# A change to a kernel

A Trainium2 kernel in raw Bass. Each change is traced through the code before it is run; then its result is given, and at the end why.

## The inputs

From the reference program:

~~~python
kernel_name = 'mk_decoder_postln_d2_seqx_r8_f2d658'
~~~

The reference program's inputs, by name, type and shape:

~~~text
x: float32 [4, 256, 256]
ctx_512: float32 [4, 256, 64]
L0_attn_slope_rate: float32 [16, 1, 1]
L0_attn_W_qkvu: float32 [1024, 256]
L0_attn_W_out: float32 [256, 256]
L0_xattn_W_k: float32 [64, 64]
L0_xattn_b_k: float32 [64]
L0_xattn_ln_gamma: float32 [256]
L0_xattn_ln_beta: float32 [256]
L0_ffn_W_router: float32 [256, 8]
L0_ffn_W_gate: float32 [256, 688]
L0_ffn_W_up: float32 [256, 688]
L0_ffn_W_down: float32 [688, 256]
L0_ffn_sA_gate: float32 [256, 8]
L0_ffn_sB_gate: float32 [8, 688]
L0_ffn_sA_up: float32 [256, 8]
L0_ffn_sB_up: float32 [8, 688]
L0_ffn_sA_down: float32 [688, 8]
L0_ffn_sB_down: float32 [8, 256]
L0_ffn_A_gate: float32 [8, 256, 8]
L0_ffn_B_gate: float32 [8, 8, 688]
L0_ffn_A_up: float32 [8, 256, 8]
L0_ffn_B_up: float32 [8, 8, 688]
L0_ffn_A_down: float32 [8, 688, 8]
L0_ffn_B_down: float32 [8, 8, 256]
L0_ffn_expert_bias: float32 [8]
L1_attn_w_norm: float32 [256]
L1_attn_W_in: float32 [256, 1024]
L1_attn_conv_w: float32 [4, 512]
L1_attn_conv_b: float32 [512]
L1_attn_W_xp: float32 [512, 160]
L1_attn_W_dt: float32 [128, 512]
L1_attn_b_dt: float32 [512]
L1_attn_A_log: float32 [512, 16]
L1_attn_D: float32 [512]
L1_attn_W_out: float32 [512, 256]
L1_ffn_router_w: float32 [16, 256]
L1_ffn_w_gate: float32 [16, 256, 176]
L1_ffn_w_up: float32 [16, 256, 176]
L1_ffn_w_down: float32 [16, 176, 256]
L1_ffn_sh_gate: float32 [256, 704]
L1_ffn_sh_up: float32 [256, 704]
L1_ffn_sh_down: float32 [704, 256]
L1_ffn_sh_gate_w: float32 [256, 1]
~~~

## The kernel

This version passes the check below. Parts that the changes do not touch are left out, as marked.

~~~python
from contextlib import ExitStack
import concourse.bass as bass
from concourse import mybir
F32 = mybir.dt.float32
BF16 = mybir.dt.bfloat16
ALU = mybir.AluOpType
ACT = mybir.ActivationFunctionType
AX_X = mybir.AxisListType.X
P = 128
B, S, D = 4, 256, 256
TT, KT = S // P, D // P
H0, HD0 = 16, 16
CD = 64
E0, RANK, DFF = 8, 8, 688
E0S = E0 + 1
LR = E0S * RANK
MT0 = -(-DFF // P)
DI, NS, DTR, NCONV = 512, 16, 128, 4
DT = DI // P
NK = NS // 2
NSTEP = 2 * NK
HQ, HKV, HD1 = 32, 8, 8
HG = HQ // HKV
E1, TOP1, IE, ISH = 16, 4, 176, 704
MTE = E1 * IE // P
MTS = -(-ISH // P)
MT1 = MTE + MTS
MW_RING = 5
NEG = -1e30
HW = 48
C_IDENT, C_DIST, C_CAUSAL, C_HEADMASK, C_PARTID, C_END = 0, 128, 384, 640, 648, 680
V_WN, V_CW, V_CB, V_BDT, V_D, V_ALOG, V_BK, V_BCS, V_END = 0, 2, 18, 22, 26, 30, 94, 95, 96
R_GAMMA, R_BETA, R_BK, R_EB, R_SLOPE, R_END = 0, 256, 512, 576, 584, 600
PAIRS = [f"at{i}" for i in range(H0 // 2)]
FFN_G = [f"fg{m}" for m in range(MT0)]
STEPS = [f"s{n}" for n in range(NSTEP)]
BMAX = [f"bm{i}" for i in range(HQ // 2)]
BG = [f"bg{g}{c}" for g in range(HKV) for c in "ab"]
BE = [f"be{m}" for m in range(MT1)]
FRONT = (["load", "qkv"] + PAIRS + ["oa", "ob", "xa", "xb", "xc", "xd", "fa1", "fa2", "fa3"] + FFN_G +
         ["fd1", "fd2", "fd3", "m1", "m2", "m3", "m4", "m5", "d1", "d2", "d3", "d4"] + STEPS + ["u1", "u2"])
BACK = ["bq1", "bq2", "bq3"] + BMAX + BG + ["ba1", "ba2", "br1", "br2", "br3"] + BE + ["bout"]
AFTER = {"load": 2, "qkv": 1, "at0": 1, "at1": 1, "at2": 2, "at3": 2, "at5": 3, "at6": 2, "at7": 3, "oa": 2, "ob":
         2, "xa": 1, "xb": 2, "xc": 4, "xd": 3, "fa1": 1, "fa2": 1, "fa3": 2, "fg0": 1, "fg1": 1, "fg2": 1, "fg3":
         1, "fg4": 1, "fg5": 2, "fd1": 1, "fd2": 1, "fd3": 1, "m1": 1, "m2": 2, "m5": 2, "d1": 1, "d2": 2, "d3": 2,
         "d4": 1, "s0": 1, "s1": 1, "s2": 1, "s3": 1, "s4": 1, "s5": 1, "s6": 1, "s7": 1, "s8": 1, "s9": 1, "s11":
         2, "s15": 1}
AFTER_PE = {"load": 2, "qkv": 1, "at0": 1, "at1": 2, "at2": 2, "at3": 1, "at5": 3, "at6": 2, "at7": 3, "oa": 2,
            "ob": 2, "xa": 1, "xb": 2, "xc": 4, "xd": 3, "fa1": 2, "fa3": 2, "fg0": 1, "fg1": 1, "fg2": 1, "fg3": 1,
            "fg4": 1, "fg5": 2, "fd1": 1, "fd2": 1, "fd3": 1, "m1": 1, "m2": 2, "m5": 2, "d1": 1, "d2": 2, "d3": 2,
            "d4": 1, "s0": 1, "s1": 1, "s2": 1, "s3": 1, "s4": 1, "s5": 1, "s6": 1, "s7": 1, "s8": 1, "s9": 1,
            "s10": 1, "s11": 1, "s15": 1}
AFTER_DVE = {"load": 2, "qkv": 1, "at0": 1, "at1": 1, "at2": 2, "at3": 2, "at5": 3, "at6": 2, "at7": 3, "oa": 2,
             "ob": 2, "xa": 1, "xb": 2, "xc": 4, "xd": 3, "fa1": 1, "fa2": 1, "fa3": 2, "fg0": 1, "fg1": 1, "fg2":
             1, "fg3": 1, "fg4": 1, "fg5": 2, "fd1": 1, "fd2": 1, "fd3": 1, "m1": 1, "m2": 2, "m5": 2, "d1": 1,
             "d2": 2, "d3": 2, "d4": 1, "s0": 1, "s1": 1, "s2": 1, "s3": 1, "s4": 1, "s5": 1, "s6": 1, "s7": 1,
             "s8": 1, "s9": 1, "s11": 2, "s15": 1}
def merged(after):
    assert sum(after.values()) == len(BACK)
    back, out = iter(BACK), []
    for ph in FRONT:
        out += [("F", ph)] + [("B", next(back)) for _ in range(after.get(ph, 0))]
    return out
class Steps:
    def __init__(self, sem, known, ahead):
        self.sem, self.known, self.ahead = sem, known, ahead
        self.number, self.count, self.seen = {}, 0, 0
        self.total = known["total"] if known else 1
        self.base = self.total * ahead
    def begin(self):
        if self.count:
            assert self.count == self.seen or not self.seen
            self.seen = self.count
        self.count = 0
    def step(self, name=None):
        self.count += 1
        if name is not None:
            self.number[name] = self.count
        return self.sem
    def at(self, name, b):
        number = self.known["number"][name] if self.known else 1
        return self.sem, b * self.total + (number + self.base)
    def last(self, b):
        return self.sem, b * self.total + (self.count + self.base)
    def end(self, b):
        return self.sem, b * self.total + (self.total + self.base)
def build(nc, ins, out, known):
    ctx = ExitStack()
    with ctx:
        def sb(name, shape, dt=F32):
            return ctx.enter_context(nc.sbuf_tensor(name, shape, dt))
        def sem(name):
            return ctx.enter_context(nc.semaphore(name))
        FA = E0 + 2 * LR
        FDN = D + LR
# ... lines 96 to 120 left out
        ident_bf = sb("ident_bf", [P, P], BF16)
# ... lines 122 to 138 left out
        xa = sb("xa", [P, TT, D])
        xb = sb("xb", [P, TT, D])
# ... lines 141 to 162 left out
        A_RING = 6
# ... lines 164 to 179 left out
        CW = S + NCONV - 1
        xc = arena[:, 4608:4608 + DT * CW].rearrange("p (d n) -> p d n", d=DT)
        acc = arena[:, 5664:6688]
        th_c = arena[:, 6688:7712]
# ... lines 184 to 190 left out
        yz = arena[:, 8192:9216].rearrange("p (d n) -> p d n", d=DT)
        dtr, bct, bcr = arena[:, 9216:9472], arena[0:32, 9472:9728], arena[0:32, 9728:9984]
        bcm = arena[0:32, 9984:10112].bitcast(BF16)
        x4 = sb("x4", [P, TT, D])
        x5 = sb("x5", [P, TT, D])
        xq = sb("xq", [P, TT, D])
        c_tok = sb("c_tok", [P, TT, CD])
        kr = sb("kr", [P, TT, CD])
        v32 = sb("v32", [P, TT, HKV, 32])
        big = sb("big", [P, 4096], BF16)
        q_sl = big[:, 0:4096].rearrange("p (t h n) -> p (t h) n", t=TT, h=HQ)
        q_tr = big[:, 0:4096].rearrange("p (t h n) -> p t h n", t=TT, h=HQ // 2)
        k_tok = sb("k_tok", [P, TT, HKV, P], BF16)
        k_sl = k_tok[:, :, :, :].rearrange("p t g (v w) -> p (t g) v w", v=2)
        probs = big[:, :].bitcast(F32).rearrange("p (r n) -> p r n", r=4)
        q_t = sb("q_t", [P, HQ // 2, S], BF16)
        k_t = sb("k_t", [P, HKV, S], BF16)
        ao = q_t[:, :, :].rearrange("p h t -> p (h t)").bitcast(F32).rearrange("p (g t) -> p g t", g=HKV)
        nmx = sb("nmx", [P, TT, 2, HQ // 2])
        nmb = sb("nmb", [P, TT, HQ], BF16)
        nm_t = sb("nm_t", [HQ, S], BF16)
        rec = sb("rec", [P, 4, 16])
        st6b = sb("st6b", [P, TT, 6])
        mvb = sb("mvb", [P, TT, 2])
        veb = sb("veb", [P, TT])
        rsb = sb("rsb", [P, TT])
        smb = sb("smb", [P, 16])
        lg1 = sb("lg1", [P, TT, E1 + 1])
        pr1 = sb("pr1", [P, TT, E1 + 8])
        rp1 = sb("rp1", [P, TT, E1 + 8])
        v81 = sb("v81", [P, TT, 8])
        tr1 = sb("tr1", [P, TT, 8])
        cb = sb("cb", [P, TT, 32])
        cbr = sb("cbr", [P, TT, 32])
        cp = sb("cp", [P, TT, 96], BF16)
        c_t = sb("c_t", [P, S], BF16)
        crs = ao[:, 0:4, :].rearrange("p (r m) n -> p r m n", r=2)
        thg, hraw = ao[:, 4:6, :], ao[:, 6:8, :]
        spare = sb("spare", [P, (KT + 3) * S])
        x5t = spare[:, 0:KT * S].rearrange("p (k t) -> p k t", k=KT)
        hid1 = spare[:, KT * S:(KT + 3) * S].rearrange("p (r t) -> p r t", r=3)
        F = [ctx.enter_context(nc.psum_tensor(f"F{i}", [P, 512], F32)) for i in range(4)]
        K = [ctx.enter_context(nc.psum_tensor(f"B{i}", [P, 512], F32)) for i in range(4)]
        def two(bank):
            return bank[:, :].rearrange("p (t n) -> p t n", t=2)
        def halfword(bank):
            return bank[:, :].bitcast(BF16)
        names = ["pe_front", "act_front", "dve_front", "pool_front", "pe_back", "act_back", "dve_back", "pool_back"]
        steps = {n: Steps(sem(n), known.get(n), n.endswith("back")) for n in names}
        pf, af, df, gf, pb, ab, db, gb = (steps[n] for n in names)
        consts_in = sem("consts_in")
        weights_in = sem("weights_in")
        l0_in, f_in = sem("l0_in"), sem("f_in")
        x_in = sem("x_in")
        c_in = sem("c_in")
        mw_in = [sem(f"mw_in{i}") for i in range(MW_RING)]
        nm_in = sem("nm_in")
        out_done = sem("out_done")
        init = sem("init")
        expand_filled = sem("expand_filled")
        init_v = sem("init_v")
        init_a = sem("init_a")
        N_INIT, N_INIT_V, N_INIT_A = 14, 6, 17
        ORDER, ORDER_PE, ORDER_DVE = merged(AFTER), merged(AFTER_PE), merged(AFTER_DVE)
        block = ctx.enter_context(nc.Block())
        def run(eng, front, back, begin_f, begin_b, order):
            def fresh():
                for n in begin_f + begin_b:
                    n.begin()
            for ph in FRONT:
                front(0, ph)
            with eng.Fori(1, B) as b:
                fresh()
                for stream, ph in order:
                    (front if stream == "F" else back)(b if stream == "F" else b - 1, ph)
            fresh()
            for ph in BACK:
                back(B - 1, ph)
            fresh()
        def head(n):
            q, j = divmod(n, 4)
            return 8 * (q // 2) + 2 * j + q % 2
        def later(b):
            return not (isinstance(b, int) and b == 0)
        @block.sync
        def _(sp):
            sp.dma_start(arena[:, 0:C_END], ins["consts"]).then_inc(consts_in, 16)
            sp.dma_start(rows[:, :], ins["rows"]).then_inc(consts_in, 16)
            sp.dma_start(vec[:, :], ins["vec"]).then_inc(consts_in, 16)
            sp.dma_start(wk[:, :], ins["wk"]).then_inc(consts_in, 16)
            def load(b):
                row = bass.ds(b, 1)
                sp.dma_start(w_l0, ins["w_l0"]).then_inc(l0_in, 16)
                sp.dma_start(x_tok[:, :, :], ins["x_tok"][row].rearrange("o p t n -> p (o t) n")).then_inc(x_in, 16)
                sp.dma_start(x_t[:, :, :], ins["x_t"][row].rearrange("o p t n -> p (o t) n")).then_inc(x_in, 16)
                sp.dma_start(ctx_t[:, :], ins["ctx_t"][row].rearrange("o p n -> (o p) n")).then_inc(x_in, 16)
            def front(b, ph):
                if ph == "ob":
                    sp.wait_ge(*pf.at("wo", b))
                    sp.dma_start(w_f, ins["w_f"]).then_inc(f_in, 16)
                    if later(b):
                        sp.wait_ge(*gf.at("k_split", b - 1))
                    sp.dma_start(c_tok[:, :, :], ins["c_tok"][bass.ds(b, 1)].rearrange("o p t n -> p (o t) n"))\
                        .then_inc(c_in, 16)
                if ph == "m5" and not (isinstance(b, int) and b == B - 1):
                    sp.wait_ge(*pf.at("down", b))
                    sp.wait_ge(*df.at("x_tok_read", b))
                    load(b + 1)
            def back(b, ph):
                if ph == "bq1":
                    sp.wait_ge(*pb.at(f"down{MT1 - 1}", b - 1))
                    for m in range(MW_RING):
                        sp.dma_start(mw[:, m, :], ins["w_moe"][m]).then_inc(mw_in[m], 16)
                if ph == "bg0a":
                    sp.wait_ge(*ab.at("nm_t", b))
                    for v in range(2):
                        sp.dma_start(q_t[64 * v + HW:64 * v + HW + 1, :, :], nm_t[HQ // 2 * v:HQ // 2 * v + HQ // 2, :])\
                            .then_inc(nm_in, 16)
                if ph in BE and BE.index(ph) + MW_RING < MT1:
                    m = BE.index(ph)
                    sp.wait_ge(*pb.at(f"down{m}", b))
                    sp.dma_start(mw[:, m % MW_RING, :], ins["w_moe"][m + MW_RING])\
                        .then_inc(mw_in[m % MW_RING], 16)
                if ph == "bout":
                    sp.wait_ge(*db.at("y", b))
                    sp.dma_start(out[bass.ds(b, 1)].rearrange("o (t p) n -> p (o t) n", p=P), x5[:, :, :])\
                        .then_inc(out_done, 16)
            load(0)
            sp.dma_start(w_lb[:, :], ins["w_lb"]).then_inc(weights_in, 16)
            sp.dma_start(w_m[:, :], ins["w_m"]).then_inc(weights_in, 16)
            sp.dma_start(wr1[:, :, :], ins["wr1"]).then_inc(weights_in, 16)
            for ph in FRONT:
                front(0, ph)
            with sp.Fori(1, B - 1) as b:
                for stream, ph in ORDER:
                    (front if stream == "F" else back)(b if stream == "F" else b - 1, ph)
            for stream, ph in ORDER:
                (front if stream == "F" else back)(B - 1 if stream == "F" else B - 2, ph)
            for ph in BACK:
                back(B - 1, ph)
            sp.wait_ge(out_done, 16 * B)
        @block.gpsimd
        def _(pool):
# ... lines 334 to 350 left out
            for i, s_ in enumerate((pb, gb, db, ab)):
                g.memset(x4[:, 0, i:i + 1], 0.0).then_inc(s_.sem, s_.total)
            def fill_expand():
                g.memset(expand[:, :], 0.5).then_inc(expand_filled, 1)
# ... lines 355 to 367 left out
            def settle():
                g.tensor_tensor(idle_g[:, :], ones[:, :], ones[:, :], ALU.mult).then_inc(gf.step(), 1)
            def rsqrt(dst, src, wait, steps_, name):
                pool.wait_ge(*wait)
                g.tensor_tensor(dst[:, :], src[:, :], minus_half[:, :], ALU.pow).then_inc(steps_.step(name), 1)
# ... lines 373 to 385 left out
            def front(b, ph):
# ... lines 387 to 409 left out
                if ph == "m2":
# ... lines 411 to 413 left out
                    settle()
                    g.memset(q_sl[:, :, HW:], 0.0).then_inc(gf.step("zero_q"), 1)
                    g.tensor_copy(v32[:, :, :, 0:HD1], c_tok[:, :, :].rearrange("p t (g d) -> p t g d", d=HD1))\
                        .then_inc(gf.step("v32"), 1)
# ... lines 418 to 421 left out
                    def slot(j):
                        return k_sl[:, :, :, 8 * j:8 * j + 8]
# ... lines 424 to 455 left out
        def _(act):
# ... lines 457 to 460 left out
            for h in range(H0):
                a.activation(decay[:, h, :], arena[:, C_DIST:C_DIST + S], ACT.Exp,
                             scale=rows[:, R_SLOPE + h:R_SLOPE + h + 1]).then_inc(init_a, 1)
            def copy(dst, src, steps_, name, **kw):
                a.activation(dst, src, ACT.Copy, **kw).then_inc(steps_.step(name), 1)
            def front(b, ph):
# ... lines 467 to 500 left out
                if ph == "xd":
                    act.wait_ge(*df.at("nmx", b))
                    for t in range(TT):
                        a.activation(ee[:, t, :], en[:, t, :], ACT.Exp, bias=small[:, t:t + 1],
# ... lines 505 to 538 left out
                if ph in ("m4", "m5"):
                    i = ("m4", "m5").index(ph)
                    act.wait_ge(*df.at(f"conv{i}", b))
                    half = slice(512 * i, 512 * i + 512)
                    a.activation(th_u[:, half], acc[:, half], ACT.Tanh, scale=0.5).then_inc(af.step(f"th_u{i}"), 1)
                if ph == "m4":
                    for i in range(2):
# ... lines 546 to 551 left out
                if ph == "d2":
# ... lines 553 to 559 left out
                    act.wait_ge(*pf.at("bct", b))
                    copy(bct[:, :], F[2][0:32, 0:S], af, "bct", scale=vec[0:32, V_BCS:V_BCS + 1])
                    act.wait_ge(*af.last(b))
                    a.activation(e1, e1, ACT.Exp, scale=-1.0).then_inc(af.step("e1"), 1)
# ... lines 564 to 568 left out
                if ph == "d4":
# ... lines 570 to 572 left out
                    for bank in F[0:2]:
                        a.activation(two(bank)[:, :, 0:1].rearrange("p t o -> p (t o)"), minus_half[:, :], ACT.Copy,
                                     scale=0.0).then_inc(af.step(), 1)
                    act.wait_ge(*df.at("delta", b))
                    scan_decay(b, 0)
                if ph in STEPS[:-1]:
                    scan_decay(b, STEPS.index(ph) + 1)
            def scan_decay(b, n):
                dp, k = divmod(n, NK)
                for i in range(2):
                    if n >= 1:
                        act.wait_ge(*df.at(f"scan{n - 1}_{i}", b))
                    d = 2 * dp + i
                    for s in range(2):
                        j = d * NS + 2 * k + s
                        ins_ = a.activation(two(F[i])[:, s, 1:S], delta[:, d, 1:S], ACT.Exp, scale=a_neg[:, j:j + 1])
                    ins_.then_inc(af.step(f"dA{n}_{i}"), 1)
            def replicate(b, k):
                act.wait_ge(*pf.at(f"rep{k}", b))
                copy(b_rep[:, k, :], F[(k + 1) % 4][:, :], af, f"rep{k}")
            def back(b, ph):
                if ph == "bq1":
                    act.wait_ge(*pb.at("kt0", b))
                    copy(k_t[:, 0:4, :].rearrange("p g t -> p (g t)"), halfword(K[0]), ab, "kt0")
                if ph == "bq2":
                    act.wait_ge(*gf.at("zero_q", b))
                    act.wait_ge(*df.at("x4", b))
                    xf = x4[:, :, :].rearrange("p t (h d) -> p (t h) d", d=HD1)
                    qf = xq[:, :, :].rearrange("p t (h d) -> p (t h) d", d=HD1)
                    copy(q_sl[:, :, 0:8], xf, ab, "qh")
                    act.wait_ge(*db.at("qr", b))
                    copy(q_sl[:, :, 16:24], qf, ab, "qm")
                    act.wait_ge(*db.at("qr2", b))
                    copy(q_sl[:, :, 40:48], qf, ab, "ql")
                if ph == "bq3":
                    for i in (0, 2):
                        act.wait_ge(*pb.at(f"qt{i}", b))
                        copy(q_t[:, 4 * i:4 * i + 4, :].rearrange("p h t -> p (h t)"), halfword(K[i]), ab, f"qt{i}")
                if ph in BG:
                    gi, half = divmod(BG.index(ph), 2)
                    if gi == 0 and half == 0:
                        act.wait_ge(*pb.at("nm_t", b))
                        copy(nm_t[:, :], halfword(K[2])[0:HQ, 0:S], ab, "nm_t")
                    for j in (2 * half, 2 * half + 1):
                        m = 4 * gi + j
                        act.wait_ge(*pb.at(f"sT{m}", b))
                        if gi >= 1:
                            act.wait_ge(*pb.at(f"av{gi - 1}" if half else f"avh{gi - 1}", b))
                        a.activation(probs[:, m % 4, :], K[m % 2][:, :], ACT.Exp).then_inc(ab.step(f"p{m}"), 1)
                if ph == "br1":
                    act.wait_ge(*pb.at("x5t", b))
                    copy(x5t[:, :, :], two(K[0]), ab, "x5t")
                if ph == "br2":
                    act.wait_ge(*pb.at("lg", b))
                    copy(lg1[:, :, :], two(K[1])[:, :, 0:E1 + 1], ab, "lg1")
                    act.wait_ge(*db.at("nm1", b))
                    for t in range(TT):
                        a.activation(pr1[:, t, 0:E1], lg1[:, t, 0:E1], ACT.Exp, bias=smb[:, t:t + 1],
                                     accum_out=smb[:, 2 + t:3 + t]).then_inc(ab.step(f"pr{t}"), 1)
                    a.activation(smb[:, 4:6], lg1[:, :, E1:E1 + 1].rearrange("p t o -> p (t o)"), ACT.Tanh, scale=0.5)\
                        .then_inc(ab.step("tsg"), 1)
                if ph == "br3":
                    act.wait_ge(*pb.at("c_t", b))
                    copy(c_t[0:96, :], halfword(K[2])[0:96, 0:S], ab, "c_t")
                if ph in BE:
                    m = BE.index(ph)
                    p = m // 2
                    act.wait_ge(*pb.at(f"gu{m}", b))
# ... lines 641 to 644 left out
                    if m % 2 == 0:
                        act.wait_ge(*pb.at(f"cr{p}", b))
                        if p >= 2:
                            act.wait_ge(*gb.at(f"hid{2 * p - 3}", b))
                        copy(crs[:, p % 2, :, :], two(K[2]), ab, f"cr{p}")
            run(act, front, back, [af], [ab], ORDER)
        @block.tensor
        def _(pe):
            t_ = nc.tensor
            def mm(dst, lhsT, rhs, start, stop):
                return t_.matmul(dst, lhsT, rhs, start=start, stop=stop, skip_group_check=True)
            def turn(bank, src, steps_, name):
                for k in range(KT):
                    for t in range(TT):
                        last = t_.transpose(bank[:, k * S + t * P:k * S + t * P + P], src[:, t, k * P:k * P + P],
                                            ident[:, :])
                last.then_inc(steps_.step(name), 1)
            def project(bank, w, cols, src, steps_, name):
                for i, c in enumerate(cols):
                    for k in range(KT):
                        last = mm(bank[:, i * S:i * S + S], w[:, k, c:c + P], src[:, k, :], k == 0, k == KT - 1)
                last.then_inc(steps_.step(name), 1)
            def linear_av(b, q):
                f, par = q // 2, q % 2
                for s in range(TT):
                    for j in range(4):
                        r = (4 * q + j) % A_RING
                        w = att[:, r, 0:S] if s == 0 else att[:, r, S:S + P]
                        last = t_.matmul(F[3][32 * j:32 * j + 32, f * S + s * P:f * S + S],
                                         vz[:, s, 8 * f + 2 * j + par, :], w,
                                         start=(par == 0 and s == 0), stop=(par == 1 and s == 1),
                                         skip_group_check=True)
                last.then_inc(pf.step(f"av{q}"), 1)
            def spread(bank, j, name):
                for s in range(2):
                    last = mm(bank[:, s * S:s * S + S], pick[:, j + s:j + s + 1].to_broadcast([P, P]), bcp[:, :],
                              True, True)
                last.then_inc(pf.step(name), 1)
            def replicate(b, k):
                if k == 0:
                    pe.wait_ge(*df.at("bcp", b))
                    pe.wait_ge(*af.at("bct", b))
                if k >= 4:
                    pe.wait_ge(*af.at(f"rep{k - 4}", b))
                spread(F[(k + 1) % 4], 2 * k, f"rep{k}")
            def spread_c(b, n):
                if n == 0:
                    pe.wait_ge(*af.at("rep5", b))
                else:
                    pe.wait_ge(*df.at(f"hc{n - 1}", b))
                spread(F[2], NS + 2 * (n % NK), f"c{n}")
            def gate_up(m):
                for u, w in enumerate((wgate, wup)):
                    for k in range(KT):
                        mm(F[3 * (m % 2)][:, u * S:u * S + S], w[:, k, m * P:m * P + P], xt[:, k, :],
                           k == 0 and u == 0, False)
            def down0(m):
                for t in range(TT):
                    last = mm(F[1 + t][:, 0:FDN], hid0[:, m, t * P:t * P + P], wdown[:, m, :],
                              m == 0, m == MT0 - 1)
                return last
            def sum_states(b, n):
                dp, k = divmod(n, NK)
                if n == 0:
                    pe.wait_ge(*af.at(f"rep{NK - 1}", b))
                if n == NK:
                    pe.wait_ge(*df.at("y_read0", b))
                pe.wait_ge(*df.at(f"hc{n}", b))
                for i in range(2):
                    for s in range(2):
                        last = mm(F[3][:, i * S:i * S + S], ident[:, :], hb[:, n % 4, i, s * S:s * S + S],
                                  k == 0 and i == 0 and s == 0, k == NK - 1 and s == 1)
                last.then_inc(pf.step(f"y{n}"), 1)
            def scan_out(b, i):
                pe.wait_ge(*df.at(f"yz{i}", b))
                for d in (2 * i, 2 * i + 1):
                    for t in range(TT):
                        last = mm(F[0][:, t * D:t * D + D], yz[:, d, t * P:t * P + P], wmo[:, d, :],
                                  d == 0 and t == 0, d == DT - 1)
                return last
            def front(b, ph):
# ... lines 726 to 765 left out
                if ph == "oa":
# ... lines 767 to 774 left out
                    last.then_inc(pf.step("kv_tok"), 1)
                    mm(F[1][0:CD, 0:S], wk[:, :], ctx_t[:, :], True, True).then_inc(pf.step("kv_t"), 1)
                if ph == "ob":
                    pe.wait_ge(*df.at("kv", b))
# ... lines 779 to 884 left out
                if ph in STEPS:
                    n = STEPS.index(ph)
                    spread_c(b, n)
                    if n >= 1:
# ... lines 889 to 897 left out
            def attend(b, g, t):
                if t == 0 and g >= 2:
                    pe.wait_ge(*db.at(f"ao{g - 2}", b))
                for j in range(4):
                    i, v = divmod(j, 2)
                    m = 4 * g + 2 * t + v
                    pe.wait_ge(*ab.at(f"p{m}", b))
                    last = t_.matmul(K[2 + g % 2][32 * j:32 * j + 32, 0:S], v32[:, t, g, :],
                                     probs[:, m % 4, i * S:i * S + S], start=(t == 0), stop=(t == TT - 1),
                                     skip_group_check=True)
                last.then_inc(pb.step(f"av{g}" if t == TT - 1 else f"avh{g}"), 1)
            def expert_down(b, m):
                pe.wait_ge(*gb.at(f"hid{m}", b))
                for t in range(TT):
                    last = mm(K[3][:, t * D:t * D + D], hid1[:, m % 3, t * P:t * P + P],
                              mw[:, m % MW_RING, 2 * D:3 * D],
                              m == 0 and t == 0, m == MT1 - 1)
                last.then_inc(pb.step(f"down{m}"), 1)
            def back(b, ph):
                if ph in ("bq1", "bq3"):
                    if ph == "bq1":
                        pe.wait_ge(*db.end(b - 1))
                        pe.wait_ge(*gf.at("k_split", b))
                    else:
                        pe.wait_ge(*db.at("qsl", b))
                        pe.wait_ge(*ab.at("ql", b))
                    name, src, banks = ("kt", k_tok, 2) if ph == "bq1" else ("qt", q_tr, 4)
                    for i in range(banks):
                        hw = halfword(K[i])
                        for h in range(4):
                            for t in range(TT):
                                last = t_.transpose(hw[:, h * S + t * P:h * S + t * P + P],
                                                    src[:, t, 4 * i + h, :], ident_bf[:, :])
                        last.then_inc(pb.step(f"{name}{i}"), 1)
                if ph in BMAX:
                    n = BMAX.index(ph)
                    g, s = divmod(n, 2)
                    if n == 0:
                        pe.wait_ge(*ab.at("qt2", b))
                        pe.wait_ge(*db.at("qt3", b))
                    if n >= 2:
                        pe.wait_ge(*db.at(f"mx{n - 2}", b))
                    for i in range(2):
                        for v in range(2):
                            r = slice(64 * v, 64 * v + HW)
                            last = mm(K[2 * (n % 2) + v][:, i * S:i * S + S], q_t[r, 2 * g + i, s * P:s * P + P],
                                      k_t[r, g, :], True, True)
                    last.then_inc(pb.step(f"ms{n}"), 1)
                if ph in BG:
                    g, t = divmod(BG.index(ph), 2)
                    if g == 0 and t == 0:
                        pe.wait_ge(*db.at("nmb", b))
                        hw = halfword(K[2])
                        for i in range(TT):
                            last = t_.transpose(hw[0:32, i * P:i * P + P], nmb[:, i, :], ident_bf[:, :])
                        last.then_inc(pb.step("nm_t"), 1)
                        pe.wait_ge(nm_in, b * 32 + 32)
                    for v in range(2):
                        m = 4 * g + 2 * t + v
                        r = slice(64 * v, 64 * v + HW + 1)
                        if m >= 2:
                            pe.wait_ge(*ab.at(f"p{m - 2}", b))
                        mm(K[m % 2][:, :], k_t[r, g, t * P:t * P + P],
                           q_t[r, 2 * g:2 * g + 2, :].rearrange("p h t -> p (h t)"), True, True)\
                            .then_inc(pb.step(f"sT{m}"), 1)
                    if t == 1:
                        attend(b, g, 0)
                    elif g >= 1:
                        attend(b, g - 1, 1)
                if ph == "ba1":
                    attend(b, HKV - 1, 1)
                if ph == "ba2":
                    for i in range(4):
                        s, half = divmod(i, 2)
                        if i == 0:
                            pe.wait_ge(*db.at("ao7", b))
                        for g in range(4):
                            last = t_.transpose(K[i][:, g * P:g * P + P], ao[:, 4 * half + g, s * P:s * P + P],
                                                ident[:, :])
                        last.then_inc(pb.step(f"ot{i}"), 1)
                if ph == "br1":
                    pe.wait_ge(*db.at("x5", b))
                    turn(K[0], x5, pb, "x5t")
                if ph == "br2":
                    pe.wait_ge(*ab.at("x5t", b))
                    for t in range(TT):
                        for k in range(KT):
                            last = mm(two(K[1])[:, t, 0:E1 + 1], x5t[:, k, t * P:t * P + P], wr1[:, k, :],
                                      k == 0, k == KT - 1)
                    last.then_inc(pb.step("lg"), 1)
                if ph == "br3":
                    pe.wait_ge(*db.at("cp", b))
                    hw = halfword(K[2])
                    for t in range(TT):
                        last = t_.transpose(hw[0:96, t * P:t * P + P], cp[:, t, :], ident_bf[:, :])
                    last.then_inc(pb.step("c_t"), 1)
                if ph in BE:
                    m = BE.index(ph)
                    p, slot = m // 2, m % MW_RING
                    pe.wait_ge(mw_in[slot], b * (len(range(slot, MT1, MW_RING)) * 16) + (m // MW_RING) * 16 + 16)
                    if m >= 2:
                        pe.wait_ge(*db.at(f"gu{m - 2}", b))
# ... lines 1000 to 1018 left out
        def _(dve):
            v = nc.vector
            dve.wait_ge(consts_in, 64)
            v.tensor_copy(ident[:, :], arena[:, C_IDENT:C_IDENT + P]).then_inc(init_v, 1)
            v.tensor_copy(ident_bf[:, :], arena[:, C_IDENT:C_IDENT + P]).then_inc(init_v, 1)
            v.tensor_scalar(headmask[:, :], arena[:, C_HEADMASK:C_HEADMASK + 8], 0.25, None, ALU.mult)\
                .then_inc(init_v, 1)
# ... lines 1026 to 1034 left out
            def own(steps_, b):
                dve.wait_ge(*steps_.last(b))
            def settle():
                v.memset(idle_v[:, :], 0.0)
# ... lines 1039 to 1053 left out
            def ln_front(b, dst, name, mark):
                layernorm(b, xp, dst, df, gf, name, st6, mv, ve, rs)
                df.number[mark] = df.count
            def top(bi, v8, tr, rp, k, width, steps_, b):
                settle()
                for t in range(TT):
                    v.max(v8[:, t, :], bi[:, t, 0:width]).then_inc(steps_.step(), 1)
                own(steps_, b)
                v.tensor_copy(tr[:, :, 0:k], v8[:, :, 0:k]).then_inc(steps_.step(), 1)
                own(steps_, b)
                settle()
                for t in range(TT):
                    v.match_replace(rp[:, t, :], tr[:, t, :], bi[:, t, :], 2 * NEG).then_inc(steps_.step(), 1)
                own(steps_, b)
            def front(b, ph):
# ... lines 1069 to 1109 left out
                if ph == "xc":
                    dve.wait_ge(*pf.at("sim", b))
                    for t in range(TT):
                        v.bn_stats(st6[:, t, :], two(F[1])[:, t, :]).then_inc(df.step(), 1)
                    own(df, b)
                    settle()
# ... lines 1116 to 1130 left out
                    own(df, b)
                    v.tensor_reduce(small[:, 0:2], en, AX_X, ALU.max, negate=True).then_inc(df.step("nmx"), 1)
                if ph == "xd":
                    dve.wait_ge(*af.at("ex1", b))
# ... lines 1135 to 1140 left out
                if ph == "fa2":
# ... lines 1142 to 1151 left out
                    own(df, b)
                    v.tensor_reduce(small[:, 0:2], sc0[:, :, :], AX_X, ALU.add).then_inc(df.step(), 1)
                    own(df, b)
                    v.tensor_scalar(small[:, 2:4], small[:, 0:2], 1e-8, None, ALU.add).then_inc(df.step(), 1)
# ... lines 1156 to 1183 left out
                if ph == "fd3":
                    dve.wait_ge(*pf.at("down2", b))
                    for t in range(TT):
                        v.tensor_tensor(xp[:, t, :], F[1 + t][:, 0:D], xb[:, t, :], ALU.add).then_inc(df.step(), 1)
                    ln_front(b, xa, "ln3", "x3")
                if ph == "m1":
                    v.memset(xc[:, :, 0:NCONV - 1], 0.0).then_inc(df.step(), 1)
                    dve.wait_ge(*af.at("sq1", b))
                    v.tensor_scalar(ve[:, :], small[:, 4:6], 1.0 / D, 1e-5, ALU.mult, ALU.add)\
# ... lines 1193 to 1197 left out
                if ph == "m4":
                    for i in range(2):
                        dve.wait_ge(*af.at(f"xc{i}", b))
                        for k in range(NCONV):
                            if k:
# ... lines 1203 to 1264 left out
                if ph == "u2":
                    xpf, xaf = (x[:, :, :].rearrange("p t n -> p (t n)") for x in (xp, xa))
                    v.tensor_scalar(xpf, xaf, 2.0, None, ALU.mult).then_inc(df.step(), 1)
                    own(df, b)
# ... lines 1269 to 1271 left out
            def conv_silu(b, i):
                dve.wait_ge(*af.at(f"th_u{i}", b))
                half = slice(512 * i, 512 * i + 512)
                v.scalar_tensor_tensor(u2[:, 2 * i:2 * i + 2, :].rearrange("p d t -> p (d t)"), th_u[:, half], 1.0,
                                       acc[:, half], ALU.add, ALU.mult).then_inc(df.step(f"u2_{i}"), 1)
            def gated_output(b, i):
                dve.wait_ge(*pf.at(f"y{NK * i + NK - 1}", b))
                for d in (2 * i, 2 * i + 1):
                    v.scalar_tensor_tensor(yz[:, d, :], u2[:, d, :], d_half[:, d:d + 1],
                                           two(F[3])[:, d % 2, :], ALU.mult, ALU.add)\
                        .then_inc(df.step(f"y_read{i}"), 1)
                own(df, b)
                y_ = yz[:, 2 * i:2 * i + 2, :]
                v.tensor_tensor(y_, y_, sres[:, 2 * i:2 * i + 2, :], ALU.mult).then_inc(df.step(f"yz{i}"), 1)
            def back(b, ph):
                x4f, xqf, x5f = (x[:, :, :].rearrange("p t n -> p (t n)") for x in (x4, xq, x5))
                if ph == "bq1":
                    dve.wait_ge(*pb.at("kt1", b))
                    v.tensor_copy(k_t[:, 4:8, :].rearrange("p g t -> p (g t)"), halfword(K[1]))\
                        .then_inc(db.step("kt1"), 1)
                if ph == "bq3":
                    for i in (1, 3):
                        dve.wait_ge(*pb.at(f"qt{i}", b))
                        v.tensor_copy(q_t[:, 4 * i:4 * i + 4, :].rearrange("p h t -> p (h t)"), halfword(K[i]))\
                            .then_inc(db.step(f"qt{i}"), 1)
                if ph == "bq2":
                    qr = xq[:, :, :].rearrange("p t (h d) -> p (t h) d", d=HD1)
                    xf = x4[:, :, :].rearrange("p t (h d) -> p (t h) d", d=HD1)
                    dve.wait_ge(*ab.at("qh", b))
                    v.tensor_tensor(qr, xf, q_sl[:, :, 0:8], ALU.subtract).then_inc(db.step("qr"), 1)
                    v.tensor_copy(q_sl[:, :, 8:16], q_sl[:, :, 0:8]).then_inc(db.step(), 1)
                    v.tensor_copy(q_sl[:, :, 32:40], q_sl[:, :, 0:8]).then_inc(db.step(), 1)
                    dve.wait_ge(*ab.at("qm", b))
                    v.tensor_tensor(qr, qr, q_sl[:, :, 16:24], ALU.subtract).then_inc(db.step("qr2"), 1)
                    v.tensor_copy(q_sl[:, :, 24:32], q_sl[:, :, 16:24]).then_inc(db.step("qsl"), 1)
                if ph in BMAX:
                    n = BMAX.index(ph)
                    g, s = divmod(n, 2)
                    dve.wait_ge(*pb.at(f"ms{n}", b))
                    for i in range(2):
                        v.tensor_reduce(nmx[:, s, i, 2 * g:2 * g + 2], two(K[2 * (n % 2) + i]), AX_X, ALU.max,
                                        negate=True).then_inc(db.step(f"mx{n}"), 1)
                    if ph == BMAX[-1]:
                        own(db, b)
                        v.tensor_copy(nmb[:, :, :], nmx[:, :, :, :].rearrange("p t v h -> p t (v h)"))\
                            .then_inc(db.step("nmb"), 1)
                if ph in BG or ph == "ba1":
                    g = BG.index(ph) // 2 - 1 if ph in BG else HKV - 1
                    if g >= 0 and (ph == "ba1" or ph.endswith("a")):
                        dve.wait_ge(*pb.at(f"av{g}", b))
                        v.tensor_copy(ao[:, g, :], K[2 + g % 2][:, 0:S]).then_inc(db.step(f"ao{g}"), 1)
                if ph == "ba2":
                    for i in range(4):
                        s, half = divmod(i, 2)
                        dve.wait_ge(*pb.at(f"ot{i}", b))
                        o = K[i][:, :].rearrange("p (h c) -> p h c", c=32)
                        v.reciprocal(rec[:, i, :], o[:, :, HD1:HD1 + 1].rearrange("p h o -> p (h o)"))\
                            .then_inc(db.step(), 1)
                        own(db, b)
                        v.tensor_tensor(xq[:, s, half * P:half * P + P].rearrange("p (h d) -> p h d", d=HD1),
                                        o[:, :, 0:HD1], rec[:, i, :].unsqueeze(2).to_broadcast([P, 16, HD1]),
                                        ALU.mult).then_inc(db.step(), 1)
                    own(db, b)
                    v.tensor_tensor(xqf, xqf, x4f, ALU.add).then_inc(db.step("x4_read"), 1)
# ... lines 1336 to 1338 left out
                    db.number["x5"] = db.count
                if ph == "br2":
                    dve.wait_ge(*ab.at("lg1", b))
                    v.tensor_reduce(smb[:, 0:2], lg1[:, :, 0:E1], AX_X, ALU.max, negate=True)\
                        .then_inc(db.step("nm1"), 1)
                    dve.wait_ge(*ab.at("tsg", b))
                    v.reciprocal(smb[:, 6:8], smb[:, 2:4]).then_inc(db.step(), 1)
# ... lines 1346 to 1355 left out
                    own(db, b)
                    v.tensor_reduce(smb[:, 8:10], cb[:, :, 0:E1], AX_X, ALU.add).then_inc(db.step(), 1)
                    own(db, b)
                    v.tensor_scalar(smb[:, 10:12], smb[:, 8:10], 1e-9, None, ALU.max).then_inc(db.step(), 1)
                    own(db, b)
                    v.reciprocal(smb[:, 12:14], smb[:, 10:12]).then_inc(db.step(), 1)
# ... lines 1362 to 1391 left out
def kernel(**inputs):
# ... lines 1393 to 1397 left out
    def tiles(w, rows_=None):
        k, n = w.shape
        t = -(-k // P)
        full = np.zeros((t * P, n), f)
        full[:k] = w
        return full.reshape(t, P, n).transpose(1, 0, 2)
    def wide(w, n):
        full = np.zeros((w.shape[0], n), f)
        full[:, :w.shape[1]] = w
        return full
    def flat(*parts):
        return np.ascontiguousarray(np.concatenate([p.reshape(p.shape[0], -1) for p in parts], axis=1))
    def lora_a(experts, shared):
        return np.concatenate([experts.transpose(1, 0, 2).reshape(shared.shape[0], -1), shared], axis=1)
    def lora_b(experts, shared):
        return np.concatenate([experts.reshape(-1, shared.shape[1]), shared], axis=0)
# ... lines 1414 to 1416 left out
        np.eye(P, dtype=f), np.maximum(m - p, 0).astype(f), (m >= p).astype(f),
        (p // HD0 == np.arange(8)[None, :]).astype(f), (p % 32 == np.arange(32)[None, :]).astype(f)], axis=1)
    bcs = np.where(p < NS, 0.25, 0.5).astype(f)
    def column(v):
        return v.reshape(-1, P).T
# ... lines 1422 to 1445 left out
    def units(experts, shared):
        w = np.zeros((D, MT1 * P), f)
        w[:, :E1 * IE] = experts.transpose(1, 0, 2).reshape(D, -1)
        w[:, E1 * IE:E1 * IE + ISH] = shared
        return w.reshape(KT, P, MT1, P).transpose(2, 1, 0, 3).reshape(MT1, P, -1)
# ... lines 1451 to 1461 left out
    def program(known):
        nc = bacc.Bacc("TRN2", target_bir_lowering=False, num_devices=1)
        ins = {k: nc.dram_tensor("in_" + k, v.shape, mybir.dt.from_np(v.dtype), kind="ExternalInput").ap()
               for k, v in arrays.items()}
        out = nc.dram_tensor("y", (B, S, D), F32, kind="ExternalOutput").ap()
        return nc, build(nc, ins, out, known)
# ... lines 1468 to 1472 left out
~~~

## The check

Each version is built for the chip and then run in the instruction-level simulator with its race detector on. The run must end, and the outputs must be finite and agree with the reference within bounds. A version can fail by a data race, a semaphore race, a deadlock, NaN or inf, wrong values, a read of memory that it has not written, or a refusal by the build. The simulator fills memory that was never written with NaN and refuses most reads of bytes that still belong to an earlier tile. The race detector takes semaphore waits and drains, with what follows from them, as order. Queue order serves between TensorE's matmuls and transposes, except in the row-tile case below; on another engine it does not order a compute instruction's write after an earlier compute instruction's read, whatever the distance. It also counts as data races, when nothing orders them, two engines on one PSUM bank and 32-partition quadrant, reads included; two matmuls from different row tiles of one tiling mode into one bank and quadrant; and two Pool instructions in which different Q7 cores both read or both write the same 16 partitions, the cores being counted from each operand's start partition. A wait on an engine's compute instruction covers its earlier compute instructions. Most reads of SBUF or PSUM bytes last written under another tensor's name are refused, padding included.

## Change 1, to the kernel above

~~~diff
--- before.py
+++ after.py
@@ -39,19 +39,19 @@
 BE = [f"be{m}" for m in range(MT1)]
 FRONT = (["load", "qkv"] + PAIRS + ["oa", "ob", "xa", "xb", "xc", "xd", "fa1", "fa2", "fa3"] + FFN_G +
          ["fd1", "fd2", "fd3", "m1", "m2", "m3", "m4", "m5", "d1", "d2", "d3", "d4"] + STEPS + ["u1", "u2"])
-BACK = ["bq1", "bq2", "bq3"] + BMAX + BG + ["ba1", "ba2", "br1", "br2", "br3"] + BE + ["bout"]
-AFTER = {"load": 2, "qkv": 1, "at0": 1, "at1": 1, "at2": 2, "at3": 2, "at5": 3, "at6": 2, "at7": 3, "oa": 2, "ob":
-         2, "xa": 1, "xb": 2, "xc": 4, "xd": 3, "fa1": 1, "fa2": 1, "fa3": 2, "fg0": 1, "fg1": 1, "fg2": 1, "fg3":
+BACK = ["bq1", "bq2", "bq3"] + BMAX[:9] + ["bn0"] + BMAX[9:] + BG[:1] + ["bn1"] + BG[1:] + ["ba1", "ba2", "br1", "br2", "br3"] + BE + ["bout"]
+AFTER = {"load": 2, "qkv": 1, "at0": 1, "at1": 1, "at2": 2, "at3": 2, "at5": 4, "at6": 2, "at7": 3, "oa": 2, "ob":
+         3, "xa": 1, "xb": 2, "xc": 4, "xd": 3, "fa1": 1, "fa2": 1, "fa3": 2, "fg0": 1, "fg1": 1, "fg2": 1, "fg3":
          1, "fg4": 1, "fg5": 2, "fd1": 1, "fd2": 1, "fd3": 1, "m1": 1, "m2": 2, "m5": 2, "d1": 1, "d2": 2, "d3": 2,
          "d4": 1, "s0": 1, "s1": 1, "s2": 1, "s3": 1, "s4": 1, "s5": 1, "s6": 1, "s7": 1, "s8": 1, "s9": 1, "s11":
          2, "s15": 1}
-AFTER_PE = {"load": 2, "qkv": 1, "at0": 1, "at1": 2, "at2": 2, "at3": 1, "at5": 3, "at6": 2, "at7": 3, "oa": 2,
-            "ob": 2, "xa": 1, "xb": 2, "xc": 4, "xd": 3, "fa1": 2, "fa3": 2, "fg0": 1, "fg1": 1, "fg2": 1, "fg3": 1,
+AFTER_PE = {"load": 2, "qkv": 1, "at0": 1, "at1": 2, "at2": 2, "at3": 1, "at5": 4, "at6": 2, "at7": 3, "oa": 2,
+            "ob": 3, "xa": 1, "xb": 2, "xc": 4, "xd": 3, "fa1": 2, "fa3": 2, "fg0": 1, "fg1": 1, "fg2": 1, "fg3": 1,
             "fg4": 1, "fg5": 2, "fd1": 1, "fd2": 1, "fd3": 1, "m1": 1, "m2": 2, "m5": 2, "d1": 1, "d2": 2, "d3": 2,
             "d4": 1, "s0": 1, "s1": 1, "s2": 1, "s3": 1, "s4": 1, "s5": 1, "s6": 1, "s7": 1, "s8": 1, "s9": 1,
             "s10": 1, "s11": 1, "s15": 1}
-AFTER_DVE = {"load": 2, "qkv": 1, "at0": 1, "at1": 1, "at2": 2, "at3": 2, "at5": 3, "at6": 2, "at7": 3, "oa": 2,
-             "ob": 2, "xa": 1, "xb": 2, "xc": 4, "xd": 3, "fa1": 1, "fa2": 1, "fa3": 2, "fg0": 1, "fg1": 1, "fg2":
+AFTER_DVE = {"load": 2, "qkv": 1, "at0": 1, "at1": 1, "at2": 2, "at3": 2, "at5": 4, "at6": 2, "at7": 3, "oa": 2,
+             "ob": 3, "xa": 1, "xb": 2, "xc": 4, "xd": 3, "fa1": 1, "fa2": 1, "fa3": 2, "fg0": 1, "fg1": 1, "fg2":
              1, "fg3": 1, "fg4": 1, "fg5": 2, "fd1": 1, "fd2": 1, "fd3": 1, "m1": 1, "m2": 2, "m5": 2, "d1": 1,
              "d2": 2, "d3": 2, "d4": 1, "s0": 1, "s1": 1, "s2": 1, "s3": 1, "s4": 1, "s5": 1, "s6": 1, "s7": 1,
              "s8": 1, "s9": 1, "s11": 2, "s15": 1}
@@ -206,9 +206,9 @@
         q_t = sb("q_t", [P, HQ // 2, S], BF16)
         k_t = sb("k_t", [P, HKV, S], BF16)
         ao = q_t[:, :, :].rearrange("p h t -> p (h t)").bitcast(F32).rearrange("p (g t) -> p g t", g=HKV)
-        nmx = sb("nmx", [P, TT, 2, HQ // 2])
-        nmb = sb("nmb", [P, TT, HQ], BF16)
-        nm_t = sb("nm_t", [HQ, S], BF16)
+        nmx = sb("nmx", [P, TT, 2, 2, HQ // 4])
+        nmb = sb("nmb", [P, TT, 2, HQ // 2], BF16)
+        nm_t = sb("nm_t", [HQ // 2, 2, S], BF16)
         rec = sb("rec", [P, 4, 16])
         st6b = sb("st6b", [P, TT, 6])
         mvb = sb("mvb", [P, TT, 2])
@@ -244,7 +244,7 @@
         x_in = sem("x_in")
         c_in = sem("c_in")
         mw_in = [sem(f"mw_in{i}") for i in range(MW_RING)]
-        nm_in = sem("nm_in")
+        nm_in = [sem(f"nm_in{i}") for i in range(2)]
         out_done = sem("out_done")
         init = sem("init")
         expand_filled = sem("expand_filled")
@@ -301,11 +301,6 @@
                     sp.wait_ge(*pb.at(f"down{MT1 - 1}", b - 1))
                     for m in range(MW_RING):
                         sp.dma_start(mw[:, m, :], ins["w_moe"][m]).then_inc(mw_in[m], 16)
-                if ph == "bg0a":
-                    sp.wait_ge(*ab.at("nm_t", b))
-                    for v in range(2):
-                        sp.dma_start(q_t[64 * v + HW:64 * v + HW + 1, :, :], nm_t[HQ // 2 * v:HQ // 2 * v + HQ // 2, :])\
-                            .then_inc(nm_in, 16)
                 if ph in BE and BE.index(ph) + MW_RING < MT1:
                     m = BE.index(ph)
                     sp.wait_ge(*pb.at(f"down{m}", b))
@@ -608,11 +603,16 @@
                     for i in (0, 2):
                         act.wait_ge(*pb.at(f"qt{i}", b))
                         copy(q_t[:, 4 * i:4 * i + 4, :].rearrange("p h t -> p (h t)"), halfword(K[i]), ab, f"qt{i}")
+                if ph in ("bn0", "bn1"):
+                    i = ("bn0", "bn1").index(ph)
+                    act.wait_ge(*pb.at(f"nm{i}", b))
+                    copy(nm_t[:, i, :], halfword(K[2])[0:HQ // 2, 0:S], ab, f"nm{i}")
+                    act.wait_ge(*ab.last(b))
+                    for v in range(2):
+                        r = 64 * v + HW
+                        act.dma_start(q_t[r:r + 1, 8 * i:8 * i + 8, :], nm_t[8 * v:8 * v + 8, i, :]).then_inc(nm_in[i], 16)
                 if ph in BG:
                     gi, half = divmod(BG.index(ph), 2)
-                    if gi == 0 and half == 0:
-                        act.wait_ge(*pb.at("nm_t", b))
-                        copy(nm_t[:, :], halfword(K[2])[0:HQ, 0:S], ab, "nm_t")
                     for j in (2 * half, 2 * half + 1):
                         m = 4 * gi + j
                         act.wait_ge(*pb.at(f"sT{m}", b))
@@ -929,9 +929,17 @@
                                 last = t_.transpose(hw[:, h * S + t * P:h * S + t * P + P],
                                                     src[:, t, 4 * i + h, :], ident_bf[:, :])
                         last.then_inc(pb.step(f"{name}{i}"), 1)
+                if ph in ("bn0", "bn1"):
+                    i = ("bn0", "bn1").index(ph)
+                    pe.wait_ge(*db.at(f"nmb{i}", b))
+                    for t in range(TT):
+                        last = t_.transpose(halfword(K[2])[0:HQ // 2, t * P:t * P + P], nmb[:, t, i, :], ident_bf[:, :])
+                    last.then_inc(pb.step(f"nm{i}"), 1)
                 if ph in BMAX:
                     n = BMAX.index(ph)
                     g, s = divmod(n, 2)
+                    if n == 9:
+                        pe.wait_ge(*ab.at("nm0", b))
                     if n == 0:
                         pe.wait_ge(*ab.at("qt2", b))
                         pe.wait_ge(*db.at("qt3", b))
@@ -945,13 +953,10 @@
                     last.then_inc(pb.step(f"ms{n}"), 1)
                 if ph in BG:
                     g, t = divmod(BG.index(ph), 2)
-                    if g == 0 and t == 0:
-                        pe.wait_ge(*db.at("nmb", b))
-                        hw = halfword(K[2])
-                        for i in range(TT):
-                            last = t_.transpose(hw[0:32, i * P:i * P + P], nmb[:, i, :], ident_bf[:, :])
-                        last.then_inc(pb.step("nm_t"), 1)
-                        pe.wait_ge(nm_in, b * 32 + 32)
+                    if t == 0 and g == 0:
+                        pe.wait_ge(*db.at(f"mx{len(BMAX) - 2}", b))
+                    if t == 0 and g % 4 == 0:
+                        pe.wait_ge(nm_in[g // 4], b * 32 + 32)
                     for v in range(2):
                         m = 4 * g + 2 * t + v
                         r = slice(64 * v, 64 * v + HW + 1)
@@ -1309,12 +1314,12 @@
                     g, s = divmod(n, 2)
                     dve.wait_ge(*pb.at(f"ms{n}", b))
                     for i in range(2):
-                        v.tensor_reduce(nmx[:, s, i, 2 * g:2 * g + 2], two(K[2 * (n % 2) + i]), AX_X, ALU.max,
-                                        negate=True).then_inc(db.step(f"mx{n}"), 1)
-                    if ph == BMAX[-1]:
+                        v.tensor_reduce(nmx[:, s, g // 4, i, 2 * (g % 4):2 * (g % 4) + 2], two(K[2 * (n % 2) + i]),
+                                        AX_X, ALU.max, negate=True).then_inc(db.step(f"mx{n}"), 1)
+                    if n % 8 == 7:
                         own(db, b)
-                        v.tensor_copy(nmb[:, :, :], nmx[:, :, :, :].rearrange("p t v h -> p t (v h)"))\
-                            .then_inc(db.step("nmb"), 1)
+                        v.tensor_copy(nmb[:, :, n // 8, :], nmx[:, :, n // 8, :, :].rearrange("p t v h -> p t (v h)"))\
+                            .then_inc(db.step(f"nmb{n // 8}"), 1)
                 if ph in BG or ph == "ba1":
                     g = BG.index(ph) // 2 - 1 if ph in BG else HKV - 1
                     if g >= 0 and (ph == "ba1" or ph.endswith("a")):
~~~

### Trace

1. Hunks in order.
- `BACK` gains `bn0` after `bm8` and `bn1` after `bg0a`; the three `AFTER` tables raise `at5` 3→4 and `ob` 2→3.
- `nmx` becomes [128,2,2,2,8], `nmb` [128,2,2,16] bf16, `nm_t` [16,2,256] bf16.
- `nm_in` becomes two semaphores.
- SP loses its `bg0a` block: the wait on `ab "nm_t"` and two DMAs.
- ACT gains `bn0/bn1`: copy K[2]→`nm_t[:, i]`, a self wait, two DMAs into `q_t` rows 48 and 112. It loses the old copy in `bg0a`.
- PE gains `bn0/bn1` transposes into K[2] and a wait at n==9. In `bg0a` the wait on `db "nmb"` and the transposes are replaced by a wait on `mx14`, and `nm_in[g//4]` is waited at g=0,4.
- DVE re-indexes `nmx` and copies `nmb` at n=7 and n=15.

2. Counts. Each table grows by 2 and `BACK` grows by 2, so the assert in `merged` holds. In `AFTER`, the cumulative count before `at5` is 2+1+1+1+2+2=9 (bq1-3, bm0-5). `at5` takes bm6, bm7, bm8, bn0; `at6` bm9, bm10; `at7` bm11-13; `oa` bm14, bm15; `ob` bg0a, bn1, bg0b. `AFTER_PE` gives 2+1+1+2+2+1=9 as well. From `ob` on the total is the old one plus 2, so every old back phase sits after the same front phase as before. The front/back interleave is preserved.

3. Indices. `nmx[:, s, g//4, i, 2*(g%4):+2]`: for g=5, half 1, columns 2:4. The matmul with `v` reads `q_t[64v.., 2g+i]` into bank `2*(n%2)+v`, so DVE's `i` is v. `nmb[:, t, i, :]` is ordered (v, h8); the transpose puts row 8v+h on partition 8v+h. The DMA sends `nm_t[8v:8v+8, i]` to `q_t[64v+48, 8i:8i+8]`; slot 8i+h = 8*(g//4)+2*(g%4)+j = 2g+j. The values land where the old layout put them. Half 0 is complete after n=0..7 (g=0..3, both s), half 1 after n=15, and `own(db, b)` precedes each copy.

4. Operands. The transpose input is [128,16] bf16, the output 16 partitions by 128 columns at even offsets from partition 0. The ACT copy reads 16 partitions from partition 0. A plain bf16→bf16 DMA issued from ACT is HWDGE, which the Trainium skill page "DMA: Bandwidth & Descriptors" lists for plain copies. No illegal operand appears.

5. `bn0` on K[2]: who used the bank last? n=7 writes K[2], K[3], and DVE reduces them. PE waits `db "nmb0"`, which follows `mx7` on DVE and so covers it. bm8 writes K[0], K[1]. ACT waits `pb "nm0"`, copies, and bm9 (K[2], K[3] again) waits `ab "nm0"` at `if n == 9`. DVE in that window reads only K[0], K[1] (mx8). Closed by `pe.wait_ge(*ab.at("nm0", b))`.

6. The `bn0` DMAs write `q_t` rows 48 and 112, slots 0:8. Earlier writers are the `qt0` copy (ACT) and `qt1` (DVE); PE at n==0 waited `qt2` and `qt3`, and ACT waits on PE's later `nm0`. Concurrent BMAX matmuls read rows `64v:64v+48` only, which excludes 48 and 112. The source read is ordered by `act.wait_ge(*ab.last(b))`. `nm_in[0]` takes two increments of 16 per batch: 32, 64, 96, 128 for b=0..3, matching `b * 32 + 32`. The next batch's DMAs follow PE's wait through the chain to `nm0`, so the count is unambiguous.

7. `bg0a` on PE: does it overwrite banks DVE still reads? `sT0` goes to K[0], `sT1` to K[1]. The last BMAX reader of these is n=14. `db.step(f"mx{n}")` is called twice per n and the number kept is the second, so `mx14` covers both reduces. DVE's n=15 reads K[2], K[3], different banks. ACT's `p0`, `p1` read K[0], K[1] after `sT`. `probs` aliases `big`, whose PE readers (`qt` transposes) precede `sT0`. This closes.

8. `bn1` on K[2]: PE waits `nmb1`, which covers `mx15`. ACT waits `nm1`, copies. The next PE write to K[2] is `attend(b, 0, 0)` in `bg0b`, into `K[2 + 0]`, after `pe.wait_ge(*ab.at("p0"))`, then p1 (m = 0, 1, 0, 1). But `p0` and `p1` are issued on ACT in `bg0a`, before the `nm1` copy in `bn1`. ACT order: p0, p1, copy nm1, DMAs, p2, p3. PE order in `bg0b`: wait p0, `sT2`; wait p1, `sT3`; then attend with waits on p0, p1 only. No PE wait reaches `ab "nm1"` before attend writes `K[2][0:32, 0:S]`.

9. Does another chain close it? In the old code the copy came before `p0` on ACT, and `nm_in` was waited too; both orders are gone for half 1, as `nm_in[1]` is waited only at g=4. Front phases between could supply an order, but by step 2 bg0a, bn1, bg0b are consecutive after `ob` on all engines, and in the final `for ph in BACK` pass there is no front at all. PE's back function is printed for these phases, and between the `nm1` transposes and attend it holds only those waits. So PE's matmul into K[2] partitions 0:32 (j=0), bytes 0..1023, is unordered against ACT's read of `halfword(K[2])[0:16, 0:256]`, bytes 0..511: same bank, same quadrant, overlapping bytes. The Trainium skill page "PSUM — Partial Sum Buffer" treats two engines on one bank and quadrant as a collision, and here it is also a write after an unordered read. It first occurs for batch 0 in the first loop trip.

10. The `bn1` DMAs write `q_t` rows 48/112, slots 8:16. `ao[:, g]` covers slots 2g, 2g+1; `ao4` onward follows `av4`, after the `nm_in[1]` wait at g=4. `sT` for g<4 reads slots 0:8 only. `ao0` follows `av0`, after `nm_in[0]`. No conflict there.

11. Deadlock check. PE `bn1` needs `nmb1`, which needs `ms15`, already issued. ACT `bn1` needs `nm1`; `p2` needs `sT2` and, for gi=0, nothing more. PE n==9 needs ACT's `bn0`, placed after `at5` on both engines. Parts of the front functions are left out; their position relative to old back phases is unchanged, and no printed line forms a cycle.

12. Weighing. Layout, semaphore counts and operands close. The one open fault is steps 8-9: `attend(b, 0, 0)` writes K[2] with no wait covering ACT's `nm1` copy from that bank. The missing order exists on every schedule, so the race detector is expected to report it in batch 0, ahead of any wrong value. The forecast is a data race on K[2].

Verdict before the run: it fails with a data race (chance of passing: 4 in 100).

### Result

The version failed with a data race.

~~~text
PsumBankConflict: PSUM bank conflict (core 0): PE WRITE(B2) and the earlier Activation READ(B2) both use PSUM bank 6, partitions 0-31, and nothing orders them: the earlier instruction is Activation instruction #169 and engine PE is only synchronized with Activation instructions through #168.
Prior Instruction I-1439 : ACT Activation wait:S[pe_back]>=R[Activation_tmp_1436] out=[dt.bfloat16@nm_t_set+256:[[512, 16], [1, 256]]] in=[dt.bfloat16@B2_set:[[1024, 16], [1, 256]], 0, 1, 0] func=ActivationFunctionType.Copy  update:S[act_back]++1
Current Instruction I-3374 :  PE Matmult wait:S[act_back]>=R[PE_tmp_3365] out=[dt.float32@B2_set:[[512, 32], [1, 256]]] in=[dt.float32@big_set:[[2048, 128], [1, 256]], dt.float32@v32_set:[[512, 128], [1, 32]]] start_tensor_calc=True stop_tensor_calc=False tile_size=(128, 32) tile_position=(0, 0) 
~~~

## Trying a fix

Steps 8 and 9 found it. The message's I-1439 is the `nm1` copy (`nm_t` offset 256, `i` = 1), Activation instruction #169; PE is synchronized only through #168. I-3374 is `attend(b, 0, 0)` into `K[2]`, partitions 0-31. PE needs a wait on `nm1` before `attend`.

~~~diff
--- before.py
+++ after.py
@@ -967,4 +967,6 @@
                             .then_inc(pb.step(f"sT{m}"), 1)
                     if t == 1:
+                        if g == 0:
+                            pe.wait_ge(*ab.at("nm1", b))
                         attend(b, g, 0)
                     elif g >= 1:
~~~

The wait puts the `attend(b, 0, 0)` writes after ACT's `nm1` read of `K[2]`. No cycle arises: that copy needs only PE's `nm1` transposes, issued one phase earlier, and ACT's `p0` and `p1` need only `sT0` and `sT1`. No step count changes. `attend(b, 1, 0)` writes `K[3]`, whose last reader `mx15` is covered by the `nmb1` wait. The remaining risk is a second fault hidden behind the first, perhaps in left-out lines. A pass is likely. Chance of passing: 91 in 100.

The patched version passed the check.

The run confirms that no fault remained hidden behind the first, as far as the simulator shows; no chip was used. The patch cures the fault: `attend(b, 0, 0)`, with what TensorE issues after it, is held until the `nm1` copy has read `K[2]`. `sT2` and `sT3` are issued before the wait. The split into halves stays, and `nm_in[1]` is still first waited at g=4. What it rules out is the overlap of the copy with the `attend(b, 0, 0)` matmuls, which was the fault. No other printed place needs mending.

## Why change 1 failed

The check's rule decides: two engines on one PSUM bank and quadrant need an order. Before the change the copy preceded `p0` on ScalarE, so TensorE's wait on `p0` covered it, as did `pe.wait_ge(nm_in, b * 32 + 32)`.

A chip would be exposed too (not run): the Trainium skill, "PSUM — Partial Sum Buffer", states that such an overlap raises a collision error and mostly gives the reader wrong data. The matmul also overwrites bytes 0..511, which the copy reads.

The trace in hindsight. Step 8 decided it: "No PE wait reaches `ab "nm1"` before attend writes `K[2][0:32, 0:S]`". Step 9 ruled out other chains, and its byte ranges recount correctly.

Step 11 rested in part on left-out front and Pool lines. The calls of `run` on TensorE, VectorE and Pool are left out too, but all three printed tables put `bg0a`, `bn1` and `bg0b` in a row after `ob`, as step 9 uses. The patched version adds only the `nm1` wait, and its pass settles for the simulator the deadlock doubt, the `bn0` use of `K[2]`, the `mx14` wait, the `nm_in` counts and the new layout.

To carry over. When a PSUM evacuation is moved later in its engine's queue, find the next access to that bank and quadrant by another engine, and check that a wait ahead of it covers the moved copy: for example by naming the copy, a later compute instruction or a later drain of its engine, or through another engine or a DMA that is itself ordered after the copy. A wait that used to cover the copy by queue position stops covering it once the copy falls behind the awaited instruction.
